# A change to a kernel

A Trainium2 kernel in raw Bass. Each change is traced through the code before it is run; then its result is given, and at the end why.

## The inputs

From the reference program:

~~~python
kernel_name = 'mk_recurrent_d2_jaxref_r8_9d55b3'
~~~

The reference program's inputs, by name, type and shape:

~~~text
L0_attn_x: float32 [1, 2048, 128]
L0_attn_W: float32 [256, 128]
L0_ffn_conv_w: float32 [128, 128, 3]
L0_ffn_conv_b: float32 [128]
L0_ffn_wqkv: float32 [384, 128]
L0_ffn_bqkv: float32 [384]
L0_ffn_wo: float32 [128, 128]
L0_ffn_bo: float32 [128]
L0_ffn_ln1_g: float32 [128]
L0_ffn_ln1_b: float32 [128]
L0_ffn_gate_w: float32 [128, 8]
L0_ffn_gate_b: float32 [8]
L0_ffn_w1: float32 [8, 128, 512]
L0_ffn_b1: float32 [8, 512]
L0_ffn_w2: float32 [8, 512, 128]
L0_ffn_b2: float32 [8, 128]
L0_ffn_ln2_g: float32 [128]
L0_ffn_ln2_b: float32 [128]
L1_attn_w_norm: float32 [128]
L1_attn_W_in: float32 [512, 128]
L1_attn_W_dt: float32 [256, 256]
L1_attn_b_dt: float32 [256]
L1_attn_W_out: float32 [128, 256]
L1_ffn_Wr: float32 [128, 16]
L1_ffn_br: float32 [16]
L1_ffn_W1: float32 [16, 128, 512]
L1_ffn_W3: float32 [16, 128, 512]
L1_ffn_W2: float32 [16, 512, 128]
L1_ffn_gamma: float32 [16, 128]
L1_ffn_beta: float32 [16, 128]
~~~

## The kernel

This version passes the check below. Parts that the changes do not touch are left out, as marked.

~~~python
from contextlib import ExitStack
import concourse.bass as bass
from concourse import mybir
ALU = mybir.AluOpType
ACT = mybir.ActivationFunctionType
AX = mybir.AxisListType
F32 = mybir.dt.float32
BF16 = mybir.dt.bfloat16
U32 = mybir.dt.uint32
P = 128
N = 2048
T = N // P
CH = 512
C = N // CH
TC = CH // P
EPS = 1e-5
H = 16
DH = P // H
PARTS = 3
# ... lines 20 to 24 left out
VROW = DH + 1
VW = 32
QUADS = P // VW
BLOCKS = C * H
STEPS = TC * BLOCKS
LEAD = 8
SLOTS = 3
EARLY = 3
# ... lines 33 to 41 stand in the diff
for _name, _w in (("ident", P), ("conv", 3 * P), ("qkv", 3 * P), ("gru", 2 * P),
                  ("wo", P), ("gate", E0), ("wr", E1), ("win", 2 * INNER), ("wdt", 2 * INNER),
# ... lines 44 to 48 left out
COLS = {}
_at = 0
for _name, _w in (("conv_b", 1), ("bq", 1), ("bk", 1), ("b1", E0 * FT), ("b_dt", 2), ("w_norm", 1),
                  ("ln1_g", 1), ("ln1_b", 1), ("token", T), ("spare", NT), ("bo", 1)):
    COLS[_name] = (_at, _at + _w)
    _at += _w
COLS_W = _at
# ... lines 56 to 62 stand in the diff
W_ALL = 3 * F1
PICK = 32
class Chain:
    def __init__(self, eng, sem):
        self.eng, self.sem, self.base, self.n = eng, sem, 0, 0
    def did(self, ins):
        ins.then_inc(self.sem, 1)
        self.n += 1
    def settle(self):
        self.eng.wait_ge(self.sem, self.base + self.n)
    def step(self, ins):
        self.did(ins)
        self.settle()
    def total(self):
        return self.base + self.n
    def at(self, count):
        self.base, self.n = count, 0
class Order:
    def __init__(self, *steps):
        self.at = {step: i + 1 for i, step in enumerate(steps)}
        self.total = len(steps)
    def n(self, step, c):
        return self.at[step, c]
class Steps:
    def __init__(self, **steps):
        self.banks, self.before, at = steps, {}, 0
        for name, n in steps.items():
            self.before[name] = at
            at += n
        self.total = at
    def n(self, step, c=None):
        return self.before[step] + (self.banks[step] if c is None else c + 1)
def bank_of(n):
    return (n - 1) % 8
def build(nc, x, mats, cols, rows, b2, gains, pick, tri, ones, w1, w2, w_all, out):
    with ExitStack() as ctx:
        def sb(name, shape, dt=F32):
            return ctx.enter_context(nc.sbuf_tensor(name, shape, dt))
# ... lines 101 to 108 stand in the diff
        big = sb("big", [P, E1 * W_ALL])
        q_all = big[:, 0:H * N // 2].bitcast(BF16).rearrange("p (h n) -> p h n", h=H)
        k_all = big[:, H * N // 2:H * N // 2 + H * KEYS // 2].bitcast(BF16).rearrange("p (h n) -> p h n", h=H)
# ... lines 112 to 116 left out
        late = sb("late", [P, N])
        gate_c = late
        ones_row = sb("ones_row", [1, P])
        v_cols = sb("v_cols", [P, T * H * VROW + VW])
        V = v_cols[:, 0:T * H * VROW].rearrange("p (t h w) -> p t h w", t=T, h=H)
        o_sum = sb("o_sum", [P, 2, CH])
# ... lines 123 to 125 left out
        col_sb = sb("col_sb", [P, COLS_W])
# ... lines 127 to 141 left out
        m_turned = sb("m_turned", [P, 2, VW], BF16)
        zeros = sb("zeros", [P, TC])
# ... lines 144 to 150 stand in the diff
        gate_p = sb("gate_p", [P, T, E0])
        gate_rest = sb("gate_rest", [P, T, E0])
# ... lines 153 to 158 left out
        xn2 = xn
# ... lines 160 to 163 left out
        lam = [tmpT, ctx_sb[:, :, :].rearrange("p t d -> p (t d)")]
        z_tmp = [w1_buf[:, 0, :], w1_buf[:, 1, :], w2_buf[:, 0, :], w2_buf[:, 1, :]]
# ... lines 166 to 171 left out
        rp, place = (route[:, i * T * E1:(i + 1) * T * E1].rearrange("p (t e) -> p t e", t=T) for i in range(2))
        tot, upto = (route[:, i * T * E1:(i + 1) * T * E1].rearrange("p (e t) -> p e t", t=T) for i in range(2, 4))
# ... lines 174 to 179 stand in the diff
        hot_w = late[:, N // 2:N // 2 + T * 2 * E1].rearrange("p (t e) -> p t e", t=T)
        hot_wT = ctx_sb[0:2 * E1, :, :].rearrange("p t d -> p (t d)")
# ... lines 182 to 184 left out
        end = sb("end", [P, E1])
        pos = sb("pos", [P, 2, T])
# ... lines 187 to 209 stand in the diff
        m_dram = nc.dram_tensor("m_dram", [BLOCKS, P, VW], BF16, kind="Internal").ap()
        o_dram = nc.dram_tensor("o_dram", [C, P, H, CH], F32, kind="Internal").ap()
# ... lines 212 to 214 left out
        def col(name, i=0):
            return col_sb[:, COLS[name][0] + i:COLS[name][0] + i + 1]
        def row(name):
            return row_sb[:, ROWS[name][0]:ROWS[name][1]]
        ident = mat("ident")
# ... lines 220 to 224 left out
        cols_in = sem("cols_in")
        rows_in = sem("rows_in")
        consts_set = sem("consts_set")
        dve_chain = sem("dve_chain")
        pool_chain = sem("pool_chain")
# ... lines 230 to 257 left out
        pv_done = sem("pv_done")
# ... lines 259 to 282 left out
        h_dve = sem("h_dve")
        p_mm = sem("p_mm")
# ... lines 285 to 291 stand in the diff
        rms_inv = sem("rms_inv")
        h_norm = sem("h_norm")
        h_norm_pool = sem("h_norm_pool")
        route_exp = sem("route_exp")
        mask_set = sem("mask_set")
# ... lines 297 to 308 stand in the diff
        g_mm = sem("g_mm")
        g_act = sem("g_act")
        g_dve = sem("g_dve")
        gt_mm = sem("gt_mm")
        gt_act = sem("gt_act")
        yt_mm = sem("yt_mm")
        yt_dve = sem("yt_dve")
# ... lines 316 to 323 stand in the diff
        hot_act = sem("hot_act")
        shift_mm = sem("shift_mm")
# ... lines 326 to 343 left out
        POST_MM = Steps(O=C, Y=C, G=1, p=C, s=2)
        P_BANKS, S_BANKS = (1, 2, 3, 7), (6, 0)
        POST_ACT = Steps(Y=C, p=C, s=2)
# ... lines 347 to 355 stand in the diff
            return b // H, b % H
        def key_tile(s, r):
# ... lines 358 to 371 left out
        def load_chunk(eng, qc, p):
            a = (0, 0, 0, 1, 1, 1, 2)[p]
            at = slice(qc * CH, (qc + 1) * CH)
            for g in range(2):
                rows_of = slice(g * GROUP + p * DH, g * GROUP + (p + 1) * DH)
                eng.dma_start(q_all[rows_of, :, at], parts_dram[0, a, :, at].rearrange("(h d) n -> d h n", h=H))\
                    .then_inc(chunk_in, 16)
# ... lines 379 to 385 stand in the diff
            for c in range(C):
                sp.dma_start(x_sb[:, c * TC:(c + 1) * TC, :], xv[:, c * TC:(c + 1) * TC, :]).then_inc(x_in[c], 16)
# ... lines 388 to 396 left out
            sp.wait_ge(proj_act, PROJ.n("K", C - 1))
# ... lines 398 to 463 left out
            for k in range(4):
                w = E1 * W_ALL // 4
                sp.dma_start(big[:, k * w:(k + 1) * w], w_all[:, k * w:(k + 1) * w]).then_inc(wall_in, 16)
            for e in range(2, E0, 2):
                for par in range(2):
                    sp.wait_ge(h_mm, C * FT * (e + par - 1))
# ... lines 470 to 491 stand in the diff
            for c in range(C):
                for k, y in enumerate((y1, y2)):
                    at = k * N + c * CH
                    sp.dma_start(y[:, c * TC:(c + 1) * TC, :],
                                 yt_dram[at:at + CH, :].rearrange("(t p) d -> p t d", p=P)).then_inc(rows_back[c], 16)
# ... lines 497 to 502 left out
        def _(pool):
            ch = Chain(pool, pool_chain)
            nc.gpsimd.memset(xnT[:, 0:1], 0.0).then_inc(edges_set, 1)
            pool.wait_ge(edges_set, 1)
            nc.gpsimd.memset(xnT[:, N + 1:N + 2], 0.0).then_inc(edges_set, 1)
# ... lines 508 to 512 left out
            ch.step(nc.gpsimd.memset(v_cols[:, T * H * VROW:T * H * VROW + VW], 0.0))
            nc.gpsimd.memset(ones_row[:, :], 1.0).then_inc(consts_set, 1)
# ... lines 515 to 532 stand in the diff
                ch.step(nc.gpsimd.tensor_tensor(sT[:, at], sT[:, at], sig_h[:, at], ALU.add))
                nc.gpsimd.tensor_tensor(sT[:, at], sT[:, at], gate_z[:, at], ALU.mult).then_inc(gru_mix, 1)
            def split_maxima(b):
# ... lines 536 to 547 left out
                nc.gpsimd.tensor_tensor(m_cols[:, 2 * TC:3 * TC], m_rest[:, :], zeros[:, :], ALU.add).then_inc(mp_ready, 1)
# ... lines 549 to 558 left out
            def scale_sum(qc):
                at = slice(qc * CH, (qc + 1) * CH)
                pool.wait_ge(inv_back, 16 * (qc + 1))
                nc.gpsimd.tensor_tensor(ctxT[:, at], ctxT[:, at], o_inv, ALU.mult).then_inc(ctx_ready, 1)
# ... lines 563 to 567 left out
            for b in range(BLOCKS):
# ... lines 569 to 580 left out
                if b > H and b % H == 12:
# ... lines 582 to 612 stand in the diff
            act.dma_start(mat_sb[:, P:MATS_1], mats[:, P:MATS_1]).then_inc(mats_in, 16)
            act.dma_start(col_sb[:, :], cols[:, :]).then_inc(cols_in, 16)
# ... lines 615 to 621 left out
            nc.scalar.copy(ident_bf[:, :], ident).then_inc(identb_set, 1)
            def copy_turned(c):
# ... lines 624 to 627 left out
                nc.scalar.copy(xnT[:, 1 + c * CH:1 + (c + 1) * CH], PS[:, bank_of(n), :]).then_inc(proj_act, 1)
# ... lines 629 to 774 left out
            for c in range(C):
                act.wait_ge(second_mm, SECOND_MM.n("B", c))
                nc.scalar.activation(hT[:, c * CH:(c + 1) * CH], PS[:, bank_of(SECOND_MM.n("B", c)), :], ACT.Copy,
                                     scale=col("w_norm")).then_inc(second_act, 1)
            for j in range(2):
                for c in range(C):
                    n = SECOND_MM.n("UW"[j], c)
                    act.wait_ge(second_mm, n)
                    nc.scalar.activation(u[j][:, c * CH:(c + 1) * CH], PS[:, bank_of(n), :], ACT.Silu)\
                        .then_inc(second_act, 1)
            for j in range(2):
                for c in range(C):
                    n = SECOND_MM.n("M", j * C + c)
                    act.wait_ge(second_mm, n)
                    if j:
                        act.wait_ge(te_set, 1)
                    nc.scalar.activation(lam[j][:, c * CH:(c + 1) * CH], PS[:, bank_of(n), :], ACT.Sigmoid,
                                         bias=col("b_dt", j)).then_inc(second_act, 1)
            act.wait_ge(pos_set, 1)
            act.wait_ge(hot_w_set, 2)
            for j in range(2):
                for c in range(C):
# ... lines 797 to 845 stand in the diff
            act.wait_ge(yt_mm, NT)
            act.wait_ge(g_mm, NT)
            for c in range(C):
                act.wait_ge(shift_mm, c + 1)
                nc.scalar.copy(chunk_shift(c), PS[:, C + c, :].rearrange("p (t d) -> p t d", t=TC)).then_inc(shift_act, 1)
# ... lines 851 to 855 left out
        def _(dve):
# ... lines 857 to 1031 left out
            v.tensor_tensor(rp[:, :, :], PS[:, bank_of(SECOND_MM.n("L")), 0:T * E1].rearrange("p (t e) -> p t e", e=E1),
                            row("br").unsqueeze(1).broadcast_to([P, T, E1]), ALU.add).then_inc(second_dve, 1)
# ... lines 1034 to 1052 left out
                ch.did(v.tensor_tensor(hot[:, k, :, :], row("iota")[:, 0:E1].unsqueeze(1).broadcast_to([P, T, E1]),
                                       over_e(top_f[:, k, :]), ALU.is_equal))
# ... lines 1055 to 1063 left out
            ch.step(v.tensor_scalar(te_thr[:, :], row("iota")[:, 0:T], float(P), None, ALU.mult))
# ... lines 1065 to 1075 left out
            v.tensor_tensor(place[:, :, :], upto[:, :, :].rearrange("p e t -> p t e"), kb[:, 0, :, :],
                            ALU.add).then_inc(second_dve, 1)
            dve.wait_ge(second_dve, SECOND_DVE.n("K"))
# ... lines 1079 to 1108 stand in the diff
                v.tensor_tensor(chunk(s1, c), PS[:, bank_of(n), :].rearrange("p (t d) -> p t d", t=TC),
# ... lines 1110 to 1177 stand in the diff
                dve.wait_ge(shift_act, c + 1)
                g1, g2 = (PS[:, 2 * c:2 * c + 2, :].rearrange("p b (i w) -> p (b i) w", i=2)[:, :, i * P:(i + 1) * P]
# ... lines 1180 to 1184 left out
                v.tensor_tensor(chunk(y1, c), chunk(y1, c), chunk_shift(c), ALU.add).then_inc(mixed, 1)
            for c in range(C):
                dve.wait_ge(silu1, c + 1)
                ch.step(v.tensor_tensor(chunk(y1, c), chunk(y1, c), chunk(s1, c), ALU.mult))
                v.tensor_tensor(chunk(x_sb, c), chunk(x_sb, c), chunk(y1, c), ALU.add).then_inc(done, 1)
        @block.tensor
        def _(pe):
            pe.wait_ge(ident_in, 16)
            def transposes(c):
                def mms(bank):
                    for i in range(TC):
                        pe.wait_ge(xn_ready, c * TC + i + 1)
                        last = pe.transpose(bank[:, i * P:(i + 1) * P], xn[:, c * TC + i, :], ident)
                    return last
                return mms
            def conv(c):
                def mms(bank):
                    pe.wait_ge(proj_act, PROJ.n("T", min(c + 1, C - 1)))
                    for k in range(3):
                        last = pe.matmul(bank, mat("conv")[:, k * P:(k + 1) * P], xnT[:, c * CH + k:c * CH + k + CH],
# ... lines 1205 to 1210 left out
            def values(c):
                def mms(bank):
                    pe.matmul(bank, ones_row[:, :], row("bv")[0:1, :], start=True, stop=False)
                    for i in range(TC):
                        t = c * TC + i
                        last = pe.matmul(bank[:, i * P:(i + 1) * P], xcT[:, t * P:(t + 1) * P],
# ... lines 1217 to 1219 left out
            def first(step, c, mms):
# ... lines 1221 to 1319 left out
            def fill(step, c, mms):
                mms(PS[:, bank_of(POST_MM.n(step, c)), :]).then_inc(post_mm, 1)
# ... lines 1322 to 1346 left out
                fill("Y", c, turn_tiles(lambda i: x1[:, c * TC + i, :]))
# ... lines 1348 to 1376 left out
            def fill(step, c, mms):
                mms(PS[:, bank_of(SUM_MM.n(step, c)), :]).then_inc(sum_mm, 1)
            def turn_sum(c):
                pe.wait_ge(r_dve, c + 1)
                fill("R", c, turn_tiles(lambda i: ctxT[:, (c * TC + i) * P:(c * TC + i + 1) * P]))
# ... lines 1382 to 1396 left out
            for c in range(C):
                def mms(bank):
                    for i in range(TC):
                        last = pe.transpose(bank[0:E0, i * P:(i + 1) * P], gate_p[:, c * TC + i, :], ident)
# ... lines 1401 to 1404 left out
            for c in range(2):
                def mms(bank):
                    for i in range(2 * TC):
                        last = pe.transpose(bank[0:PARTS * PICK, i * P // 2:(i + 1) * P // 2].bitcast(BF16),
# ... lines 1409 to 1423 left out
                fill("S", c, turn_tiles(lambda i: sT[:, (c * TC + i) * P:(c * TC + i + 1) * P]))
            def fill(step, c, mms):
                mms(PS[:, bank_of(SECOND_MM.n(step, c)), :]).then_inc(second_mm, 1)
            pe.wait_ge(sum_act, C)
            pe.wait_ge(sum_dve, C)
            def logits(c):
                pe.wait_ge(second_act, SECOND_ACT.n("A", c))
                for t in range(c * TC, (c + 1) * TC):
                    last = pe.matmul(PS[:, bank_of(SECOND_MM.n("L")), t * E1:(t + 1) * E1], xn2T[:, t * P:(t + 1) * P],
# ... lines 1433 to 1436 left out
                fill("A", c, turn_tiles(lambda i: xn2[:, c * TC + i, :]))
# ... lines 1438 to 1445 left out
                fill("B", c, turn_tiles(lambda i: hN[:, c * TC + i, :]))
            def from_h(part, c):
                return lambda bank: pe.matmul(bank, mat("win")[:, part * P:(part + 1) * P],
                                              hT[:, c * CH:(c + 1) * CH], start=True, stop=True)
# ... lines 1450 to 1460 left out
            for c in range(C):
                if c == C - 1:
                    pe.wait_ge(second_act, SECOND_ACT.n("U", 0))
                fill("W", c, from_h(1, c))
            for j in range(2):
                for c in range(C):
                    def mms(bank):
                        for i in range(2):
                            at = (i * 2 + j) * P
                            last = pe.matmul(bank, mat("wdt")[:, at:at + P], u[i][:, c * CH:(c + 1) * CH],
# ... lines 1471 to 1473 left out
                    if j == 0:
                        pe.wait_ge(second_act, SECOND_ACT.n("W", c))
# ... lines 1476 to 1485 stand in the diff
                        at = slice((c * TC + i) * P, (c * TC + i + 1) * P)
                        for j in range(2):
# ... lines 1488 to 1552 stand in the diff
            pe.wait_ge(g_dve, NT)
            for c in range(C):
                for i in range(TC):
                    mm = pe.transpose(PS[0:2 * E1, c, i * P:(i + 1) * P], hot_w[:, c * TC + i, :], ident)
                mm.then_inc(hot_mm, 1)
            pe.wait_ge(yt_dve, NT)
            pe.wait_ge(xt_act, NT)
            for c in range(C):
                pe.wait_ge(hot_act, c + 1)
                for i in range(TC):
                    at = slice((c * TC + i) * P, (c * TC + i + 1) * P)
                    mm = pe.matmul(PS[:, C + c, i * P:(i + 1) * P], hot_wT[:, at], gains_sb[:, 2 * P:3 * P],
                                   start=True, stop=True)
                mm.then_inc(shift_mm, 1)
# ... lines 1567 to 1572 left out
def kernel(**inputs):
# ... lines 1574 to 1588 left out
    cols = {"conv_b": g["L0_ffn_conv_b"][:, None], "bq": bqkv[0][:, None], "bk": bqkv[1][:, None],
# ... lines 1590 to 1592 left out
            "token": np.arange(N, dtype=np.float32).reshape(T, P).T,
# ... lines 1594 to 1600 stand in the diff
    w_all = np.concatenate([g["L1_ffn_W1"], g["L1_ffn_W3"], tiles(g["L1_ffn_W2"])], axis=2)
    pick = np.zeros((PARTS, PICK, E0, P), np.uint16)
# ... lines 1603 to 1627 left out
~~~

## The check

Each version is built for the chip and then run in the instruction-level simulator with its race detector on. The run must end, and the outputs must be finite and agree with the reference within bounds. A version can fail by a data race, a semaphore race, a deadlock, NaN or inf, wrong values, a read of memory that it has not written, or a refusal by the build. The simulator fills memory that was never written with NaN and refuses most reads of bytes that still belong to an earlier tile.

## Change 1, to the kernel above

~~~diff
--- before.py
+++ after.py
@@ -33,9 +33,10 @@
 E0, F0 = 8, 512
 E1, F1 = 16, 512
 FT = F0 // P
-LOOP = 8
-NT = LOOP * -(-((2 * N + (P - 1) * E1) // P) // LOOP)
-ROW_W = P + 2
+NT = 16 * -(-((2 * N + (P - 1) * E1) // P) // 16)
+GROUPS = [*(range(i, i + 4) for i in range(0, NT - 4, 4)), range(NT - 4, NT - 2), range(NT - 2, NT - 1),
+          range(NT - 1, NT)]
+XT, RING = 4, 16
 INNER = 2 * P
 MATS = {}
 _at = 0
@@ -56,7 +57,7 @@
 ROWS = {}
 _at = 0
 for _name, _w in (("bv", CH), ("ln2_g", P), ("ln2_b", P),
-                  ("gate_b", E0), ("br", E1), ("iota", NT)):
+                  ("gate_b", E0), ("br", E1), ("iota", P)):
     ROWS[_name] = (_at, _at + _w)
     _at += _w
 ROWS_W = _at
@@ -101,8 +102,7 @@
         def sem(name):
             return ctx.enter_context(nc.semaphore(name))
         x_sb = sb("x_sb", [P, T, P])
-        xn_rows = sb("xn_rows", [P, T, ROW_W])
-        xn = xn_rows[:, :, 0:P]
+        xn = sb("xn", [P, T, P])
         xnT = sb("xnT", [P, N + 2])
         sT = sb("sT", [P, N])
         xcT = sb("xcT", [P, N])
@@ -144,7 +144,7 @@
         den = sb("den", [P, QUADS, CH // 8])
         probs = [ctx_sb[:, :, :].rearrange("p t d -> p (t d)").rearrange("p (s q) -> p s q", s=TC),
                  xnT[:, 0:N].rearrange("p (s q) -> p s q", s=TC),
-                 xn_rows[:, :, :].rearrange("p t d -> p (t d)")[:, 0:N].rearrange("p (s q) -> p s q", s=TC)]
+                 xn[:, :, :].rearrange("p t d -> p (t d)").rearrange("p (s q) -> p s q", s=TC)]
         ctxT = tmpT
         x1 = xn
         x1T = xnT[:, 0:N]
@@ -174,6 +174,15 @@
         rs = sb("rs", [P, T])
         top = sb("top", [P, T, 8])
         top_i = sb("top_i", [P, T, 8], U32)
+        near_i, far_i = (gate_rest[:, :, :].rearrange("p t e -> p (t e)")[:, i * 2 * T:(i + 1) * 2 * T].bitcast(U32)
+                         .rearrange("p (k t) -> p k t", k=2) for i in range(2))
+        slots = den[:, :, :].rearrange("p a q -> p (a q)")
+        found, slot_f = slots[:, 0:2 * NT], slots[:, 2 * NT:3 * NT]
+        near, far = (slots[:, at:at + 2 * T].rearrange("p (k t) -> p k t", k=2) for at in (3 * NT, 3 * NT + 2 * T))
+        in_tile = v_cols[:, 0:T * P].bitcast(BF16).rearrange("p (k t r) -> p k t r", k=2, t=T)
+        of_tile = [a.bitcast(BF16).rearrange("p (t n) -> p t n", t=T) for a in (
+            late[:, 0:T * NT], o_sum[:, :, :].rearrange("p a q -> p (a q)")[:, 0:T * NT])]
+        dest, token = (gate_p[:, :, :].rearrange("p t e -> p (t e)")[:, i * NT:(i + 1) * NT].bitcast(U32) for i in range(2))
         top_f = sb("top_f", [P, 2, T])
         wgt = sb("wgt", [P, 2, T])
         hot = w2_buf[:, 0, :].rearrange("p (k t e) -> p k t e", k=2, t=T)
@@ -187,23 +196,18 @@
         pos_i = sb("pos_i", [P, 2, T], U32)
         te_thr = sb("te_thr", [P, T])
         te = sb("te", [P, NT])
-        other = sb("other", [P, 4])
-        dest_f = sb("dest_f", [P, NT])
-        dest = sb("dest", [P, LOOP], U32)
         te_i = sb("te_i", [1, NT], U32)
         te_cmp = hN[:, 0:NT * E1 // P, :].rearrange("p a b -> p (a b)").rearrange("p (t e) -> p t e", e=E1)
-        xt = late[:, 0:4 * ROW_W].rearrange("p (s w) -> p s w", s=4)
+        xt = late[:, 0:XT * P].rearrange("p (s w) -> p s w", s=XT)
         xtT = w1_buf[:, 1, :].rearrange("p (s d) -> p s d", s=4)
         hid = v_cols[:, 0:2 * CH].rearrange("p (s f) -> p s f", s=2)
         hidT = w2_buf
-        y_ring = xnT[:, 0:LOOP * P].rearrange("p (s d) -> p s d", s=LOOP)
-        y_mom = sb("y_mom", [P, LOOP, 2])
-        y_st = sb("y_st", [P, LOOP, 6])
-        y_rstd = sb("y_rstd", [P, LOOP])
-        FILL = NT // 4
+        y_ring = xnT[:, 0:RING * P].rearrange("p (s d) -> p s d", s=RING)
+        y_mom = sb("y_mom", [P, RING, 2])
+        y_st = sb("y_st", [P, RING, 6])
+        y_rstd = sb("y_rstd", [P, RING])
         spare = col_sb[:, COLS["spare"][0]:COLS["spare"][1]]
-        empty = v_cols[:, 0:FILL * ROW_W].rearrange("p (n w) -> p n w", w=ROW_W)
-        xg_dram = nc.dram_tensor("xg_dram", [NT * P, ROW_W], F32, kind="Internal").ap()
+        xn_dram = nc.dram_tensor("xn_dram", [N, P], F32, kind="Internal").ap()
         yt_dram = nc.dram_tensor("yt_dram", [3 * N + NT * P, P], F32, kind="Internal").ap()
         PS = ctx.enter_context(nc.psum_tensor("PS", [P, 8, CH], F32))
         parts_dram = nc.dram_tensor("parts_dram", [2, PARTS, P, N], BF16, kind="Internal").ap()
@@ -285,7 +289,12 @@
         y_mm = sem("y_mm")
         r_dve = sem("r_dve")
         wall_in = sem("wall_in")
-        zero_out = sem("zero_out")
+        xn_out = sem("xn_out")
+        far_set = sem("far_set")
+        number_set = sem("number_set")
+        in_tile_set = sem("in_tile_set")
+        of_tile_set = sem("of_tile_set")
+        token_set = sem("token_set")
         norm3 = sem("norm3")
         rms_sum = sem("rms_sum")
         rms_root = sem("rms_root")
@@ -297,12 +306,13 @@
         pos_set = sem("pos_set")
         hot_w_set = sem("hot_w_set")
         te_set = sem("te_set")
-        scattered = sem("scattered")
         second_mm = sem("second_mm")
         second_act = sem("second_act")
         second_dve = sem("second_dve")
-        z_used = sem("z_used")
+        z0_used = sem("z0_used")
+        z1_used = sem("z1_used")
         s_gated = sem("s_gated")
+        lam_scan = sem("lam_scan")
         xt_in = [sem(f"xt_in{i}") for i in range(4)]
         xt_mm = sem("xt_mm")
         xt_act = sem("xt_act")
@@ -316,8 +326,6 @@
         y_var = sem("y_var")
         y_std = sem("y_std")
         y_norm = sem("y_norm")
-        other_set = sem("other_set")
-        dest_set = sem("dest_set")
         y_out = sem("y_out")
         rows_back = [sem(f"rows_back{c}") for c in range(C)]
         hot_mm = sem("hot_mm")
@@ -347,9 +355,9 @@
         POST_DVE = Steps(O=C, G=1)
         HB, PB = 4, 6
         SUM_MM = Steps(R=C, S=C)
-        SECOND_MM = Steps(A=C, L=1, B=C, U=C, K=1, W=C, M=2 * C, Z=2 * C, Y=C)
+        SECOND_MM = Steps(A=C, L=1, B=C, U=C, K=1, W=C, M=2 * C, R=1, Z=2 * C, Y=C)
         SECOND_ACT = Steps(A=C, B=C, U=C, W=C, M=2 * C, Z=2 * C)
-        SECOND_DVE = Steps(L=1, K=1, Y=C)
+        SECOND_DVE = Steps(L=1, K=1, R=1, Y=C)
         H1B, H3B, GB, XB, YB = 0, 2, 4, 5, 6
         SB, MB, PVB = 0, SLOTS, SLOTS + 4
         def block_of(b):
@@ -379,7 +387,8 @@
         def chunk_shift(c):
             return big[:, c * CH:(c + 1) * CH].rearrange("p (t d) -> p t d", t=TC)
         def z_memory_free(eng):
-            eng.wait_ge(z_used, 2 * C)
+            eng.wait_ge(z0_used, C)
+            eng.wait_ge(z1_used, C)
         @block.sync
         def _(sp):
             xv = x.rearrange("(t p) d -> p t d", p=P)
@@ -470,22 +479,10 @@
                     sp.dma_start(w1_buf[:, par, :], w1[e + par]).then_inc(w1_in[par], 16)
                     sp.wait_ge(y_mm, C * FT * (e + par - 1))
                     sp.dma_start(w2_buf[:, par, :], w2[e + par]).then_inc(w2_in[par], 16)
-            sp.wait_ge(scattered, 16 * 2 * T)
-            def load_tile(n, k):
-                sp.dma_start(xt[:, k, :], xg_dram[bass.ds(n * P, P), :]).then_inc(xt_in[k], 16)
-            for k in range(4):
-                load_tile(k, k)
-            for k in range(4):
-                sp.wait_ge(xt_mm, k + 1)
-                sp.wait_ge(dest_set, k + 1)
-                load_tile(4 + k, k)
-            with sp.Fori(1, NT // LOOP) as b:
-                for half in range(2):
-                    for k in range(4):
-                        n = LOOP * b + 4 * half + k
-                        sp.wait_ge(xt_mm, n - 3)
-                        sp.wait_ge(dest_set, n - 3)
-                        load_tile(n, k)
+            for c in range(C):
+                sp.wait_ge(norm3, (c + 1) * TC)
+                sp.dma_start(xn_dram.rearrange("(t p) d -> p t d", p=P)[:, c * TC:(c + 1) * TC, :],
+                             xn2[:, c * TC:(c + 1) * TC, :]).then_inc(xn_out, 16)
             z_memory_free(sp)
             sp.wait_ge(s_gated, C)
             sp.wait_ge(y_out, 16 * NT)
@@ -515,18 +512,6 @@
             pool.wait_ge(consts_set, 2)
             ch.step(nc.gpsimd.memset(reset[:, :, :], 1.0))
             ch.step(nc.gpsimd.memset(reset[:, :, 0:1], 0.0))
-            def clear_slots():
-                pool.wait_ge(pv_done, STEPS)
-                ch.step(nc.gpsimd.memset(empty[:, :, :], 0.0))
-                pool.wait_ge(cols_in, 16)
-                ch.step(nc.gpsimd.memset(empty[:, :, P + 1:P + 2], -1.0))
-                for k in range(NT // FILL):
-                    if k > 0:
-                        pool.wait_ge(zero_out, 16 * k)
-                    ch.step(nc.gpsimd.tensor_copy(empty[:, :, P:P + 1],
-                                                  spare[:, k * FILL:(k + 1) * FILL].unsqueeze(2)))
-                    pool.dma_start(xg_dram.rearrange("(n p) d -> p n d", p=P)[:, k * FILL:(k + 1) * FILL, :],
-                                   empty[:, :, :]).then_inc(zero_out, 16)
             def mix_gates(c):
                 at = slice(c * CH, (c + 1) * CH)
                 pool.wait_ge(gates_set, 2 * (c + 1))
@@ -582,31 +567,40 @@
                     scale_sum(b // H - 1)
             sum_quads(C - 1)
             scale_sum(C - 1)
-            clear_slots()
-            pool_total = ch.total()
             pool.wait_ge(rms_inv, 1)
             pool.wait_ge(norm3, T)
             for t in range(T // 2, T):
                 nc.gpsimd.tensor_scalar(hN[:, t, :], xn2[:, t, :], rms[:, t:t + 1], None, ALU.mult)\
                     .then_inc(h_norm_pool, 1)
-            pool.wait_ge(zero_out, 16 * (NT // FILL))
-            pool.wait_ge(pos_set, 1)
-            for t in range(T):
-                for k in range(2):
-                    pool.indirect_dma_start(xg_dram[:, :], bass.IndirectOffsetOnAxis(ap=pos_i[:, k, t:t + 1], axis=0),
-                                            xn_rows[:, t, :], None).then_inc(scattered, 16)
-            def scatter_outputs(b, half):
-                pool.wait_ge(y_norm, b + 1)
-                ch.did(pool.nop())
-                for k in range(4 * half, 4 * half + 4):
-                    pool.indirect_dma_start(yt_dram[:, :], bass.IndirectOffsetOnAxis(ap=dest[:, k:k + 1], axis=0),
-                                            y_ring[:, k, :], None).then_inc(y_out, 16)
-            scatter_outputs(0, 0)
-            scatter_outputs(1, 1)
-            with pool.Fori(1, NT // LOOP) as b:
-                for half in range(2):
-                    scatter_outputs(2 * b + half, half)
-            pool.wait_ge(pool_chain, pool_total + NT // 4)
+            for k in range(2):
+                pool.wait_ge(far_set, k + 1)
+                nc.gpsimd.tensor_tensor(of_tile[k][:, :, 0:NT], of_tile[k][:, :, NT:2 * NT],
+                                        row("iota")[:, k * T + 1:(k + 1) * T + 1].unsqueeze(2).broadcast_to([P, T, NT]),
+                                        ALU.mult).then_inc(number_set, 1)
+            pool.wait_ge(lam_scan, 1)
+            for c in range(C):
+                pool.wait_ge(second_act, SECOND_ACT.n("Z", c))
+                nc.gpsimd.tensor_tensor(lam[0][:, c * CH:(c + 1) * CH], lam[0][:, c * CH:(c + 1) * CH], z_tmp[c],
+                                        ALU.mult).then_inc(z0_used, 1)
+            def gather_slots(n):
+                if n >= XT:
+                    pool.wait_ge(xt_mm, n - XT + 1)
+                pool.indirect_dma_start(xt[:, n % XT, :], None, xn_dram[:, :],
+                                        bass.IndirectOffsetOnAxis(ap=token[:, n:n + 1], axis=0))\
+                    .then_inc(xt_in[n % XT], 16)
+            def scatter_outputs(i):
+                pool.wait_ge(y_norm, i + 1)
+                for n in GROUPS[i]:
+                    pool.indirect_dma_start(yt_dram[:, :], bass.IndirectOffsetOnAxis(ap=dest[:, n:n + 1], axis=0),
+                                            y_ring[:, n % RING, :], None).then_inc(y_out, 16)
+            pool.wait_ge(xn_out, 16 * C)
+            pool.wait_ge(token_set, 1)
+            for n in range(NT):
+                gather_slots(n)
+                if n >= 15 and n % 4 == 3:
+                    scatter_outputs((n - 15) // 4)
+            for i in range((NT - 12) // 4, len(GROUPS)):
+                scatter_outputs(i)
         @block.scalar
         def _(act):
             act.dma_start(ident, mats[:, 0:P]).then_inc(ident_in, 16)
@@ -797,49 +791,40 @@
                     n = SECOND_MM.n("Z", j * C + c)
                     act.wait_ge(second_mm, n)
                     if j:
-                        act.wait_ge(z_used, c + 1)
+                        act.wait_ge(z0_used, c + 1)
                     nc.scalar.activation(z_tmp[c], PS[:, bank_of(n), :], ACT.Silu).then_inc(second_act, 1)
-            def copy_slots(n, k):
+            def copy_slots(n):
                 act.wait_ge(xt_mm, n + 1)
-                if not (isinstance(n, int) and n < 4):
+                if n >= XT:
                     act.wait_ge(g_mm, n - 3)
-                nc.scalar.copy(xtT[:, k % 4, :], PS[:, XB, 0:P]).then_inc(xt_act, 1)
-            def gate_slots(n, k):
+                nc.scalar.copy(xtT[:, n % 4, :], PS[:, XB, 0:P]).then_inc(xt_act, 1)
+            def gate_slots(n):
                 act.wait_ge(g_mm, n + 1)
-                if not (isinstance(n, int) and n < 2):
+                if n >= 2:
                     act.wait_ge(gt_mm, n - 1)
-                nc.scalar.activation(hid[:, k % 2, :], PS[:, H1B + k % 2, :], ACT.Silu).then_inc(g_act, 1)
-            def copy_hidden(n, k):
+                nc.scalar.activation(hid[:, n % 2, :], PS[:, H1B + n % 2, :], ACT.Silu).then_inc(g_act, 1)
+            def copy_hidden(n):
                 act.wait_ge(gt_mm, n + 1)
-                if not (isinstance(n, int) and n < 2):
+                if n >= 2:
                     act.wait_ge(yt_mm, n - 1)
-                nc.scalar.copy(hidT[:, k % 2, :], PS[:, GB, :]).then_inc(gt_act, 1)
-            def roots(b, half):
-                act.wait_ge(y_var, b + 1)
-                at = slice(4 * half, 4 * half + 4)
+                nc.scalar.copy(hidT[:, n % 2, :], PS[:, GB, :]).then_inc(gt_act, 1)
+            def roots(i):
+                act.wait_ge(y_var, i + 1)
+                at = slice(GROUPS[i][0] % RING, GROUPS[i][-1] % RING + 1)
                 nc.scalar.activation(y_rstd[:, at], y_rstd[:, at], ACT.Sqrt).then_inc(y_std, 1)
-            def experts_act(b, first, last):
-                for k in range(LOOP):
-                    n = LOOP * b + k
-                    if not (last and k == LOOP - 1):
-                        gate_slots(n + 1, k + 1)
-                    copy_hidden(n, k)
-                    if not (last and k >= LOOP - 3):
-                        copy_slots(n + 3, k + 3)
-                    if k == 1 and not first:
-                        roots(2 * b - 1, 1)
-                    if k == 5:
-                        roots(2 * b, 0)
             z_memory_free(act)
-            copy_slots(0, 0)
-            copy_slots(1, 1)
-            copy_slots(2, 2)
-            gate_slots(0, 0)
-            experts_act(0, True, False)
-            with act.Fori(1, NT // LOOP - 1) as b:
-                experts_act(b, False, False)
-            experts_act(NT // LOOP - 1, False, True)
-            roots(NT // 4 - 1, 1)
+            for n in range(3):
+                copy_slots(n)
+            gate_slots(0)
+            for n in range(NT):
+                if n + 1 < NT:
+                    gate_slots(n + 1)
+                copy_hidden(n)
+                if n + 3 < NT:
+                    copy_slots(n + 3)
+                for i, group in enumerate(GROUPS):
+                    if n == min(max(group[-1] + 2, NT - 2 if group[-1] >= NT - 6 else 0), NT - 1):
+                        roots(i)
             for c in range(C):
                 act.wait_ge(hot_mm, c + 1)
                 nc.scalar.copy(hot_wT[:, c * CH:(c + 1) * CH], PS[0:2 * E1, c, :]).then_inc(hot_act, 1)
@@ -1079,30 +1064,59 @@
             for k in range(2):
                 ch.step(v.tensor_tensor(rp[:, :, :], hot[:, k, :, :], place[:, :, :], ALU.mult))
                 ch.step(v.tensor_reduce(pos[:, k, :], rp[:, :, :], AX.X, ALU.add))
-            dve.wait_ge(cols_in, 16)
-            ch.did(v.tensor_copy(xn_rows[:, :, P:P + 1], col_sb[:, COLS["token"][0]:COLS["token"][1]].unsqueeze(2)))
-            ch.did(v.tensor_copy(xn_rows[:, :, P + 1:P + 2], top_f[:, 0, :].unsqueeze(2)))
+            v.tensor_copy(pos_i[:, :, :], pos[:, :, :]).then_inc(pos_set, 1)
+            dve.wait_ge(pos_set, 1)
+            ch.did(v.tensor_scalar(near_i[:, :, :], pos_i[:, :, :], P - 1, None, ALU.bitwise_and))
+            ch.did(v.tensor_scalar(far_i[:, :, :], pos_i[:, :, :], 7, None, ALU.logical_shift_right))
             ch.settle()
-            v.tensor_copy(pos_i[:, :, :], pos[:, :, :]).then_inc(pos_set, 1)
+            ch.did(v.tensor_copy(far[:, :, :], far_i[:, :, :]))
+            ch.did(v.tensor_copy(near[:, :, :], near_i[:, :, :]))
+            ch.settle()
+            for k in range(2):
+                v.tensor_tensor(of_tile[k][:, :, NT:2 * NT], row("iota")[:, 0:NT].unsqueeze(1).broadcast_to([P, T, NT]),
+                                far[:, k, :].unsqueeze(2).broadcast_to([P, T, NT]), ALU.is_equal).then_inc(far_set, 1)
+            for k in range(2):
+                v.tensor_tensor(in_tile[:, k, :, :], row("iota").unsqueeze(1).broadcast_to([P, T, P]),
+                                near[:, k, :].unsqueeze(2).broadcast_to([P, T, P]), ALU.is_equal).then_inc(in_tile_set, 1)
+                dve.wait_ge(number_set, k + 1)
+                v.tensor_scalar(of_tile[k][:, :, NT:2 * NT], of_tile[k][:, :, NT:2 * NT], col("token"), None, ALU.mult)\
+                    .then_inc(of_tile_set, 1)
             for k in range(2):
                 v.tensor_tensor(hot_w[:, :, k * E1:(k + 1) * E1], hot[:, k, :, :], over_e(wgt[:, k, :]), ALU.mult)\
                     .then_inc(hot_w_set, 1)
             dve.wait_ge(second_act, SECOND_ACT.n("B"))
             dve.wait_ge(second_mm, SECOND_MM.n("B"))
-            ch.step(v.tensor_tensor(te_cmp, row("iota").unsqueeze(2).broadcast_to([P, NT, E1]),
+            ch.step(v.tensor_tensor(te_cmp, row("iota")[:, 0:NT].unsqueeze(2).broadcast_to([P, NT, E1]),
                                     end[:, :].unsqueeze(1).broadcast_to([P, NT, E1]), ALU.is_ge))
             ch.step(v.tensor_reduce(te[:, :], te_cmp, AX.X, ALU.add))
             ch.step(v.tensor_scalar(te[:, :], te[:, :], float(E1 - 1), None, ALU.min))
             v.tensor_copy(te_i[:, :], te[0:1, :]).then_inc(te_set, 1)
-            dve.wait_ge(second_act, SECOND_ACT.n("M"))
-            for j in range(2):
+            def recur(j):
+                dve.wait_ge(second_mm, SECOND_MM.n("M"))
+                dve.wait_ge(second_act, SECOND_ACT.n("M", j * C + C - 1))
                 ch.step(v.scalar_tensor_tensor(u[j][:, :], lam[j][:, :], 1.0, u[j][:, :], ALU.subtract, ALU.mult))
-                ch.step(v.tensor_tensor_scan(lam[j][:, :], lam[j][:, :], u[j][:, :], 0.0, ALU.mult, ALU.subtract))
-            for j in range(2):
-                for c in range(C):
-                    dve.wait_ge(second_act, SECOND_ACT.n("Z", j * C + c))
-                    v.tensor_tensor(lam[j][:, c * CH:(c + 1) * CH], lam[j][:, c * CH:(c + 1) * CH], z_tmp[c],
-                                    ALU.mult).then_inc(z_used, 1)
+                v.tensor_tensor_scan(lam[j][:, :], lam[j][:, :], u[j][:, :], 0.0, ALU.mult, ALU.subtract)\
+                    .then_inc(lam_scan, 1)
+            def place_tokens():
+                n = SECOND_MM.n("R")
+                dve.wait_ge(second_mm, n)
+                v.tensor_copy(found[:, :], PS[:, bank_of(n), 0:2 * NT]).then_inc(second_dve, 1)
+                dve.wait_ge(second_dve, SECOND_DVE.n("R"))
+                ch.step(v.scalar_tensor_tensor(slot_f[:, :], found[:, 0:NT], float(P), found[:, NT:2 * NT],
+                                               ALU.mult, ALU.add))
+                ch.step(v.scalar_tensor_tensor(slot_f[:, :], slot_f[:, :], float(P), spare, ALU.subtract, ALU.subtract))
+                ch.step(v.scalar_tensor_tensor(slot_f[:, :], found[:, 0:NT], 1.0, slot_f[:, :], ALU.min, ALU.mult))
+                ch.step(v.tensor_tensor(slot_f[:, :], slot_f[:, :], spare, ALU.add))
+                ch.step(v.tensor_copy(dest[:, :], slot_f[:, :]))
+                v.tensor_scalar(token[:, :], dest[:, :], N - 1, None, ALU.bitwise_and).then_inc(token_set, 1)
+            recur(0)
+            place_tokens()
+            recur(1)
+            dve.wait_ge(lam_scan, 2)
+            for c in range(C):
+                dve.wait_ge(second_act, SECOND_ACT.n("Z", C + c))
+                v.tensor_tensor(lam[1][:, c * CH:(c + 1) * CH], lam[1][:, c * CH:(c + 1) * CH], z_tmp[c],
+                                ALU.mult).then_inc(z1_used, 1)
             for c in range(C):
                 n = SECOND_MM.n("Y", c)
                 dve.wait_ge(second_mm, n)
@@ -1110,68 +1124,47 @@
                                 chunk(xn2, c), ALU.add).then_inc(second_dve, 1)
             dve.wait_ge(second_dve, SECOND_DVE.n("Y"))
             dve.nop().then_inc(s_gated, C)
-            def multiply(n, k):
+            def multiply(n):
                 dve.wait_ge(g_act, n + 1)
-                v.tensor_tensor(hid[:, k % 2, :], hid[:, k % 2, :], PS[:, H3B + k % 2, :], ALU.mult).then_inc(g_dve, 1)
-            def find_rows(n, k, loads):
-                dve.wait_ge(xt_in[k % 4], 16 * loads)
-                v.tensor_scalar(other[:, k % 4:k % 4 + 1], xt[:, k % 4, P + 1:P + 2], te[:, bass.ds(n, 1)], float(N),
-                                ALU.not_equal, ALU.mult).then_inc(other_set, 1)
-                dve.wait_ge(other_set, n + 1)
-                v.tensor_tensor(dest_f[:, bass.ds(n, 1)], xt[:, k % 4, P:P + 1], other[:, k % 4:k % 4 + 1], ALU.add)\
-                    .then_inc(dest_set, 1)
-            def take_output(n, k):
+                v.tensor_tensor(hid[:, n % 2, :], hid[:, n % 2, :], PS[:, H3B + n % 2, :], ALU.mult).then_inc(g_dve, 1)
+            def take_output(n):
+                r = n % RING
                 dve.wait_ge(yt_mm, n + 1)
-                if k % 4 == 0 and not (isinstance(n, int) and n < LOOP):
-                    dve.wait_ge(y_out, 16 * n - 64)
-                v.tensor_copy(y_ring[:, k, :], PS[:, YB + k % 2, 0:P]).then_inc(yt_dve, 1)
+                if n >= RING:
+                    dve.wait_ge(y_out, 16 * (n - RING + 1))
+                v.tensor_copy(y_ring[:, r, :], PS[:, YB + n % 2, 0:P]).then_inc(yt_dve, 1)
                 dve.wait_ge(yt_dve, n + 1)
-                ch.step(v.bn_stats(y_st[:, k, :], y_ring[:, k, :]))
-                ch.did(dve.nop())
-                ch.step(v.bn_aggr(y_mom[:, k, :], y_st[:, k, :]))
-                if k % 4 == 3:
-                    v.tensor_scalar(y_rstd[:, k - 3:k + 1], y_mom[:, k - 3:k + 1, 1], EPS, None, ALU.add)\
-                        .then_inc(y_var, 1)
-            def finish_outputs(b, half):
-                dve.wait_ge(dest_set, 4 * b + 4)
-                dve.wait_ge(y_std, b + 1)
-                at = slice(4 * half, 4 * half + 4)
-                ch.did(v.reciprocal(y_rstd[:, at], y_rstd[:, at]))
-                ch.did(v.tensor_copy(dest[:, at], dest_f[:, bass.ds(4 * b, 4)]))
+                ch.step(v.bn_stats(y_st[:, r, :], y_ring[:, r, :]))
+                ch.step(v.bn_aggr(y_mom[:, r, :], y_st[:, r, :]))
+                for group in GROUPS:
+                    if n == group[-1]:
+                        at = slice(group[0] % RING, r + 1)
+                        v.tensor_scalar(y_rstd[:, at], y_mom[:, at, 1], EPS, None, ALU.add).then_inc(y_var, 1)
+            def finish_outputs(i):
+                dve.wait_ge(y_std, i + 1)
+                at = slice(GROUPS[i][0] % RING, GROUPS[i][-1] % RING + 1)
+                ch.step(v.reciprocal(y_rstd[:, at], y_rstd[:, at]))
+                for n in GROUPS[i]:
+                    r = n % RING
+                    last = v.tensor_scalar(y_ring[:, r, :], y_ring[:, r, :], y_mom[:, r, 0:1], y_rstd[:, r:r + 1],
+                                           ALU.subtract, ALU.mult)
+                    if n < GROUPS[i][-1]:
+                        ch.did(last)
                 ch.settle()
-                for k in range(4 * half, 4 * half + 4):
-                    ch.did(v.tensor_scalar(y_ring[:, k, :], y_ring[:, k, :], y_mom[:, k, 0:1], y_rstd[:, k:k + 1],
-                                           ALU.subtract, ALU.mult))
-                ch.settle()
-                dve.nop().then_inc(y_norm, 1)
-            def experts_dve(b, first, last):
-                for k in range(LOOP):
-                    n = LOOP * b + k
-                    if not (last and k == LOOP - 1):
-                        multiply(n + 1, k + 1)
-                    if not (first and k == 0):
-                        take_output(n - 1, (k - 1) % LOOP)
-                    if not (last and k >= LOOP - 3):
-                        find_rows(n + 3, k + 3, 2 * b + 1 + (k + 3) // 4)
-                    if k == 2 and not first:
-                        finish_outputs(2 * b - 1, 1)
-                    if k == 6:
-                        finish_outputs(2 * b, 0)
+                last.then_inc(y_norm, 1)
             dve.wait_ge(te_set, 1)
-            for k in range(3):
-                find_rows(k, k, 1)
-            multiply(0, 0)
-            experts_dve(0, True, False)
-            per = LOOP * 3 + 2 * (2 + 4)
-            start = ch.total()
-            with dve.Fori(1, NT // LOOP - 1) as b:
-                ch.at(start + (b - 1) * per)
-                experts_dve(b, False, False)
-                assert ch.n == per, ch.n
-            ch.at(start + (NT // LOOP - 2) * per)
-            experts_dve(NT // LOOP - 1, False, True)
-            take_output(NT - 1, LOOP - 1)
-            finish_outputs(NT // 4 - 1, 1)
+            multiply(0)
+            for n in range(NT):
+                if n + 1 < NT:
+                    multiply(n + 1)
+                if n > 0:
+                    take_output(n - 1)
+                for i, group in enumerate(GROUPS):
+                    if n == group[-1] + 3 and group[-1] < NT - 4:
+                        finish_outputs(i)
+            take_output(NT - 1)
+            for i in range(len(GROUPS) - 4, len(GROUPS)):
+                finish_outputs(i)
             for c in range(C):
                 dve.wait_ge(rows_back[c], 16 * 2)
                 dve.wait_ge(gain_mm, (c + 1) * TC)
@@ -1476,10 +1469,23 @@
                     if i == C - 1:
                         pe.wait_ge(second_dve, SECOND_DVE.n("K"))
                     fill("M", i, mms)
+            def find_slots(bank):
+                for k in range(2):
+                    pe.wait_ge(in_tile_set, k + 1)
+                    pe.wait_ge(of_tile_set, k + 1)
+                    for t in range(T):
+                        last = pe.matmul(bank[:, 0:2 * NT], in_tile[:, k, t, :], of_tile[k][:, t, :],
+                                         start=(k == 0 and t == 0), stop=(k == 1 and t == T - 1))
+                return last
+            pe.wait_ge(second_act, SECOND_ACT.n("M", 0))
+            fill("R", 0, find_slots)
             for j in range(2):
                 for c in range(C):
-                    pe.wait_ge(second_act, SECOND_ACT.n("M", j * C + c))
-                    fill("Z", j * C + c, from_h(2 + j, c))
+                    i = j * C + c
+                    pe.wait_ge(second_act, SECOND_ACT.n("M", min(i + 1, 2 * C - 1)))
+                    if i == 2 * C - 1:
+                        pe.wait_ge(second_dve, SECOND_DVE.n("R"))
+                    fill("Z", i, from_h(2 + j, c))
             for c in range(C):
                 def mms(bank):
                     for i in range(TC):
@@ -1488,65 +1494,59 @@
                             last = pe.matmul(bank[:, i * P:(i + 1) * P], lam[j][:, at],
                                              mat("wout")[:, j * P:(j + 1) * P], start=(j == 0), stop=(j == 1))
                     return last
-                pe.wait_ge(z_used, C + c + 1)
+                pe.wait_ge(z0_used, c + 1)
+                pe.wait_ge(z1_used, c + 1)
                 pe.wait_ge(second_act, SECOND_ACT.n("Z", c))
                 fill("Y", c, mms)
             def expert(n):
                 return pe.value_load(te_i[0:1, bass.ds(n, 1)], min_val=0, max_val=E1 - 1)
-            def turn_slots(n, k, loads):
-                pe.wait_ge(xt_in[k % 4], 16 * loads)
-                if not (isinstance(n, int) and n == 0):
+            def turn_slots(n):
+                pe.wait_ge(xt_in[n % XT], 16 * (n // XT + 1))
+                if n > 0:
                     pe.wait_ge(xt_act, n)
-                pe.transpose(PS[:, XB, 0:P], xt[:, k % 4, 0:P], ident).then_inc(xt_mm, 1)
-            def hidden_slots(n, k):
+                pe.transpose(PS[:, XB, 0:P], xt[:, n % XT, :], ident).then_inc(xt_mm, 1)
+            def hidden_slots(n):
                 e = expert(n)
                 pe.wait_ge(xt_act, n + 1)
-                if not (isinstance(n, int) and n < 2):
+                if n >= 2:
                     pe.wait_ge(g_dve, n - 1)
                 for b, w in ((H1B, 0), (H3B, F1)):
-                    mm = pe.matmul(PS[:, b + k % 2, :], xtT[:, k % 4, :], big[:, bass.ds(e * W_ALL + w, F1)],
+                    mm = pe.matmul(PS[:, b + n % 2, :], xtT[:, n % 4, :], big[:, bass.ds(e * W_ALL + w, F1)],
                                    start=True, stop=True)
                 mm.then_inc(g_mm, 1)
-            def turn_hidden(n, k):
+            def turn_hidden(n):
                 pe.wait_ge(g_dve, n + 1)
-                if not (isinstance(n, int) and n == 0):
+                if n > 0:
                     pe.wait_ge(gt_act, n)
                 for f in range(F1 // P):
-                    mm = pe.transpose(PS[:, GB, f * P:(f + 1) * P], hid[:, k % 2, f * P:(f + 1) * P], ident)
+                    mm = pe.transpose(PS[:, GB, f * P:(f + 1) * P], hid[:, n % 2, f * P:(f + 1) * P], ident)
                 mm.then_inc(gt_mm, 1)
-            def outputs(n, k):
+            def outputs(n):
                 e = expert(n)
                 pe.wait_ge(gt_act, n + 1)
-                if not (isinstance(n, int) and n < 2):
+                if n >= 2:
                     pe.wait_ge(yt_dve, n - 1)
                 for f in range(F1 // P):
-                    mm = pe.matmul(PS[:, YB + k % 2, 0:P], hidT[:, k % 2, f * P:(f + 1) * P],
+                    mm = pe.matmul(PS[:, YB + n % 2, 0:P], hidT[:, n % 2, f * P:(f + 1) * P],
                                    big[:, bass.ds(e * W_ALL + 2 * F1 + f * P, P)],
                                    start=(f == 0), stop=(f == F1 // P - 1))
                 mm.then_inc(yt_mm, 1)
-            def experts_pe(b, first, last):
-                for k in range(LOOP):
-                    n = LOOP * b + k
-                    if not (last and k == LOOP - 1):
-                        hidden_slots(n + 1, k + 1)
-                    if not (first and k == 0):
-                        outputs(n - 1, k + 1)
-                    turn_hidden(n, k)
-                    if not (last and k >= LOOP - 3):
-                        turn_slots(n + 3, k + 3, 2 * b + 1 + (k + 3) // 4)
             pe.wait_ge(second_act, SECOND_ACT.total)
             pe.wait_ge(second_dve, SECOND_DVE.total)
             pe.wait_ge(te_set, 1)
             pe.wait_ge(wall_in, 64)
-            turn_slots(0, 0, 1)
-            turn_slots(1, 1, 1)
-            turn_slots(2, 2, 1)
-            hidden_slots(0, 0)
-            experts_pe(0, True, False)
-            with pe.Fori(1, NT // LOOP - 1) as b:
-                experts_pe(b, False, False)
-            experts_pe(NT // LOOP - 1, False, True)
-            outputs(NT - 1, 1)
+            for n in range(3):
+                turn_slots(n)
+            hidden_slots(0)
+            for n in range(NT):
+                if n + 1 < NT:
+                    hidden_slots(n + 1)
+                if n > 0:
+                    outputs(n - 1)
+                turn_hidden(n)
+                if n + 3 < NT:
+                    turn_slots(n + 3)
+            outputs(NT - 1)
             pe.wait_ge(hot_w_set, 2)
             pe.wait_ge(gt_act, NT)
             pe.wait_ge(g_act, NT)
@@ -1594,7 +1594,7 @@
             "spare": (2 * N + np.arange(NT * P, dtype=np.float32)).reshape(NT, P).T}
     rows = {"bv": np.tile(bqkv[2], TC),
             "ln2_g": g["L0_ffn_ln2_g"], "ln2_b": g["L0_ffn_ln2_b"], "gate_b": g["L0_ffn_gate_b"],
-            "br": g["L1_ffn_br"], "iota": np.arange(NT, dtype=np.float32)}
+            "br": g["L1_ffn_br"], "iota": np.arange(P, dtype=np.float32)}
     gamma, beta = g["L1_ffn_gamma"], g["L1_ffn_beta"]
     gains = np.zeros((2, E1, 3, P), np.float32)
     gains[0, :, 0], gains[1, :, 1], gains[0, :, 2], gains[1, :, 2] = gamma, gamma, beta, beta
~~~

### Trace

1. The diff, hunk by hunk.
 - Constants: LOOP goes. NT is 16-rounded. GROUPS, XT=4 and RING=16 are new, and iota widens to P.
 - xn becomes a plain [P,T,P] tile and probs[2] follows it.
 - New aliases: near_i/far_i in gate_rest, found/slot_f/near/far in den, in_tile in v_cols, of_tile in late and o_sum, dest/token in gate_p.
 - xt shrinks to 4*P, y_ring grows to 16 slots, and xn_dram replaces xg_dram.
 - Semaphores: xn_out, far_set, number_set, in_tile_set, of_tile_set, token_set, z0_used, z1_used and lam_scan come. zero_out, scattered, z_used, other_set and dest_set go.
 - SECOND_MM and SECOND_DVE gain R.
 - SP stores xn2. Pool builds numbers, multiplies lam[0], gathers and scatters. Act, DVE and PE loops are unrolled.

2. Sizes. (4096+2032)//128 = 47, rounded up to 48, so NT stays 48. GROUPS is eleven fours (0-3 to 40-43), then 44-45, 46, 47: 14 groups. den holds 4*64=256 words, and far ends at 144+32+32=208. in_tile needs 2*16*128 bf16 = 2048 words of the 2336 in v_cols. of_tile takes 768 words: late 0:768, clear of hot_w at 1024:1536, and o_sum has 1024. dest/token end at 96 of 128. near_i/far_i end at 64. All fit; the growth in SBUF is a few hundred bytes.

3. Is the new arithmetic right? of_tile low columns hold kT+t+1 (iota slices 1..16 and 17..32, at most 32). High columns hold p, from token column 0, at most 127. Both are exact in bf16. The R matmul contracts over p with in_tile giving row r, so found = (kT+t+1, p). Times 128, plus p, minus 128 gives kN + token. `found min 1` times (that minus spare), plus spare, leaves an empty slot at its spare row. token = dest & 2047 is always in range, so padding gathers a real finite row. The values come out right.

4. PSUM banks. Counts: M 19-26, R 27, Z 28-35, Y 36-39. R is on bank 2, last used by n=19, and PE waits for act M 0. Z i reuses the bank of M i+1, matched by `min(i + 1, 2 * C - 1)`. Z 7 (n=35) is on bank 2 again and waits `SECOND_DVE.n("R")`. Y c reuses Z c's bank and keeps its wait. No bank conflict remains.

5. Can R stall? PE needs in_tile_set 2 and of_tile_set 2. DVE's second `number_set` wait needs Pool, which needs far_set 2, and both far writes are issued before. recur(0) waits for M 26, issued before R. Act's second M half needs te_set, before which DVE waits for K, number_set and B. No cycle.

6. Ordering of reused memory. Pool reads the high half of of_tile after far_set; DVE rewrites it only after number_set; PE waits of_tile_set, which follows both. Gathers into late 0:512 follow token_set, which follows R's completion, so PE has finished with of_tile[0]. z_tmp[c] is rewritten after z0_used c+1. Y waits z0 and z1. The removed cols_in wait: DVE waits on act results that use col constants, though act's own cols_in wait is in left-out lines. xn_dram is complete at xn_out 64, the full count.

7. finish_outputs. `last` is issued, `ch.settle()` follows, then y_norm is attached to `last`. So y_norm fires on the last normalisation, not after the settle. The first three write other ring slots that Pool's DMAs read. The PSUM page of the Trainium skill says VectorE is strict FIFO, so the earlier ones precede it. This one is weaker than before, but closes on that.

8. Loop progress. take_output(16) at DVE trip 17 needs scatter 0; Pool issues group 0 after gather 15, which needs xt_mm 12, reached at PE trip 8. Group j follows gather 4j+15, needing xt_mm 4j+12. roots(10) runs at act trip 46 and needs y_var 11 from DVE trip 44. roots 11, 12, 13 run at trip 47 after copy_hidden(47), which lets PE finish. Pool's tail starts at group 9, after group 8 at n=47. No deadlock.

9. Is the y_out wait exact? Old line: `if k % 4 == 0 ...: dve.wait_ge(y_out, 16 * n - 64)`. At n=8 it waits 64, and take_output(8) precedes finish_outputs(1), so only four scatters could be out: 4*16=64, a full count. At n=12 it waits 128 with eight issued. The old wait was always for everything issued.

10. New line: `dve.wait_ge(y_out, 16 * (n - RING + 1))`. At n=16 it waits 16. y_norm 1, given at trip 6, lets Pool issue scatters 0,1,2,3 back to back on the one y_out. y_norm is 3 by trip 17 (finishes at 6, 10, 14), and gather 19 needs only xt_mm 16, from PE trip 12, so scatters 4-7 can be out as well. Taken alone, a value of 16 can come from increments of scatters 0 to 7 mixed. Middle trip n=30 waits 240 (15 scatters). Last, n=47 waits 512 of up to 44*16=704.

11. Does anything else order scatter 0's read of y_ring slot 0 before `v.tensor_copy(y_ring[:, r, :]` of n=16? Pool does not wait on y_out, and gathers complete on xt_in; what those counts show of the earlier scatters is not traced here. The DMA page of the Trainium skill says the 16 engines finish independently, that DMAs in flight sharing a semaphore can fill each other's count, and that one semaphore per in-flight slot is needed. xt_in obeys that with four semaphores, one outstanding load each; y_out does not.

12. Weighing. Arithmetic, banks and progress hold. The suspected fault is the partial wait on y_out, first at n=16, which increments of different scatters might meet; the overwritten ring slot would be its consequence. It is possible rather than certain in timing, and a checker that treats one Pool queue as ordered would accept it. The forecast is a semaphore race.

Verdict before the run: it fails with a semaphore race (chance of passing: 44 in 100).

### Result

The version failed with a data race.

~~~text
RaceCondition: Single-core race (core 0)
WRITE(xnT) without proper synchronization with prior op READ(xnT) that updates y_out to 656, but this WRITE only waited on y_out >= 512. The prior op is SDMA packets on SWDGE queue 0 (qPoolDynamic) engines 0,1,2,3,4,5,6,7,8,9,10,11,12,13,14,15 (#220 on engine 0).
Prior Instruction I-2438 :  PL DMACopy out=[dt.float32@yt_dram_set:[[128, 12288], [1, 128]]] in=[dt.float32@xnT_set+1024:[[2050, 128], [1, 128]], dt.uint32@gate_p_set+40:[[128, 128], [1, 1]], R[Pool_last_index_2436]] queue=qPoolDynamic mode=Copy oob_is_err=True cce_op=AluOpType.bypass single_packet=False ant_dge_precooked=False  update:S[y_out]+=16
Current Instruction I-8637 : DVE TensorScalarPtr wait:S[dve_chain]>=370 out=[dt.float32@xnT_set+1024:[[2050, 128], [1, 128]]] in=[dt.float32@xnT_set+1024:[[2050, 128], [1, 128]], dt.float32@y_mom_set+16:[[32, 128], [1, 1]], dt.float32@y_rstd_set+8:[[16, 128], [1, 1]]] op0=AluOpType.subtract reverse0=False op1=AluOpType.mult reverse1=False apply_transpose=False is_tensor_scalar_addr=False is_scalar_tensor_tensor=False is_tensor_tensor_scan=False negate_second_output=False  update:S[dve_chain]++1
~~~

## Trying a fix

The READ is the scatter of n=40: `dest` stands at gate_p+40, its ring slot is 8 (xnT+1024) and its total is 656 = 16*41. The WRITE is the first normalisation in `finish_outputs(10)`, for slot 8 again; the 512 is what `take_output(47)` waited for. `GROUPS` has 14 entries and group 10 is 40 to 43. Since 43 < `NT - 4` = 44, the loop of `dve` finishes it at n=46. The changed tail, `for i in range(len(GROUPS) - 4, len(GROUPS))`, starts at 10 and finishes it again, with a second reciprocal, under the scatters that the first `y_norm` released. A repair must finish each group once. Starting the tail at 11 does so; a longer wait would keep the double normalisation. The printed loops for `roots` and `scatter_outputs` take every group once.

~~~diff
--- before.py
+++ after.py
@@ -1164,5 +1164,5 @@
                         finish_outputs(i)
             take_output(NT - 1)
-            for i in range(len(GROUPS) - 4, len(GROUPS)):
+            for i in range(len(GROUPS) - 3, len(GROUPS)):
                 finish_outputs(i)
             for c in range(C):
~~~

The loop now finishes groups 0 to 10 and the tail 11, 12 and 13, so `y_norm` reaches 14, one count for each scatter group. The tail writes slots 12 to 15, whose earlier scatters, 28 to 31, are covered by the wait for 512. What remains is the partial `y_out` wait named in step 10: it may still be reported as a semaphore race, although the run reached the tail without such a message. No count elsewhere uses the removed `dve_chain` steps. Chance of passing: 80 in 100.

The patched version passed the check.

The run confirms that index 10 was the double call; the patched version was not run on a chip. The patch cures the fault, adds no wait and gives up nothing of the change. A tighter bound in the loop condition, with the tail left alone, would also do. "No count elsewhere uses the removed `dve_chain` steps" rests partly on left-out lines. The pass does not prove the partial `y_out` wait safe.

## Why change 1 failed

The message gives the rule: a rewrite of a ring slot must be ordered after the DMA that reads it has completed, for instance by a wait for its increment. Before the change each half was finished once: the loop bodies called `finish_outputs(2 * b, 0)` and, but for the first, `finish_outputs(2 * b - 1, 1)`, and the tail took `NT // 4 - 1`.

A chip could be harmed (not run): nothing in the failing code orders that rewrite against the DMA read, and the extra `y_norm` could release tiles 44 and 45 before they are normalised.

The trace in hindsight. Step 7 read the body of `finish_outputs` but no step counted its calls. Step 2 already had the fourteen groups. Step 8 checked the calls of `roots` and the scatters, and left the calls of `finish_outputs` uncounted; 15 increments of `y_norm` against Pool's 14 waits would have shown the fault.

Steps 10 to 12 named the partial wait `16 * (n - RING + 1)`. The patched version keeps it and passes, so it is not what this check rejects, and step 12's forecast of a semaphore race was wrong in kind and cause. Its "Arithmetic, banks and progress hold" was also too broad, since the second call normalises tiles 40 to 43 again. The likely reason is in the gathers: before `take_output(n)` rewrites a ring slot, DVE is ordered, through PE and act, after the full `xt_in` count of a gather that Pool issued after scatter n - 16. On a chip a later scatter's increment on one engine is not ordered after an earlier scatter's on another, nor after the wait. The DMA page of the Trainium skill says that DMAs in flight can fill each other's count, so taken alone the wait on `y_out` would not show which scatters are done; no chip run was made.

To carry over. When a loop and a tail share out a set of groups, list the indices each part calls and check that every group occurs once. Where each increment is to release one group, check also that the increments are as many as the groups.
